# A change to a kernel

A Trainium2 kernel in Tile for eight cores. Each change is traced through the code before it is run; then its result is given, and at the end why.

## The inputs

From the reference program:

~~~python
kernel_name = 'mk_decoder_preln_d1_seqx_r2_2f8133'
~~~

The reference program's inputs, by name, type and shape, before any split over the cores:

~~~text
x: bfloat16 [32, 256, 512]
ctx_1024: bfloat16 [32, 256, 512]
L0_xattn_w_sim: bfloat16 [1536]
L0_xattn_b_sim: bfloat16 [1]
L0_xattn_W_qv: bfloat16 [2048, 512]
L0_xattn_b_qv: bfloat16 [512]
L0_ffn_W_r: bfloat16 [512, 512]
L0_ffn_W_k: bfloat16 [512, 512]
L0_ffn_W_v: bfloat16 [512, 512]
L0_ffn_mu_r: bfloat16 [512]
L0_ffn_mu_k: bfloat16 [512]
~~~

## The kernel

This version passes the check below.

~~~python
import math
import concourse.bass as bass
import concourse.tile as tile
from concourse import mybir
from concourse.libnrt import PhysicalAddress, get_dma_mask_from_physical, logical_to_physical_core_id
BF = mybir.dt.bfloat16
F32 = mybir.dt.float32
ALU = mybir.AluOpType
ACTF = mybir.ActivationFunctionType
AX = mybir.AxisListType
NB = 4
LATE = 7.25
PENALTY = 1.0
P = 128
D = 512
H = 16
HD = 32
SC = 1.0 / math.sqrt(HD)
SHIFT = 45.0
SAFE = 1.015
ALL = ("core_a", "core_b", "hbm")
def input_shard_spec():
    return {"x": (ALL, None, None), "ctx_1024": (ALL, None, None)}
class Tmp:
    def __init__(self, pool, shape, dtype, tag, bufs):
        self.args, self.tag, self.bufs, self.tile = (pool, shape, dtype), tag, bufs, None
        self.users, self.index = [], None
    def get(self):
        if self.tile is None:
            pool, shape, dtype = self.args
            self.tile = pool.tile(shape, dtype, name=self.tag, bufs=self.bufs)
        return self.tile
    def __getitem__(self, k):
        return self.get()[k]
class Plan:
    def __init__(self, start):
        self.ops, self.writer, self.readers, self.start = [], {}, {}, start
    def op(self, eng, us, reads, writes, tiles, fn, other=None, late=0.0):
        n = len(self.ops)
        deps = set()
        for k in list(reads) + list(writes):
            if k in self.writer:
                deps.add(self.writer[k])
        for k in writes:
            deps.update(self.readers.pop(k, ()))
            self.writer[k] = n
        for k in reads:
            self.readers.setdefault(k, []).append(n)
        for t in tiles:
            t.users.append(n)
        deps.discard(n)
        self.ops.append(dict(eng=eng, us=us, deps=deps, tiles=tiles, fn=fn, late=late, ways=[(eng, us, fn)] + ([other] if other else [])))
    def run(self):
        ops = self.ops
        succ = [[] for _ in ops]
        for n, o in enumerate(ops):
            for d in o["deps"]:
                succ[d].append(n)
        path = [0.0] * len(ops)
        for n in reversed(range(len(ops))):
            path[n] = ops[n]["us"] + max([path[m] + 0.19 for m in succ[n]], default=0.0)
        prio = [path[n] - ops[n]["late"] for n in range(len(ops))]
        end = [None] * len(ops)
        missing = [len(o["deps"]) for o in ops]
        ready = [0.0] * len(ops)
        todo = {n for n in range(len(ops)) if not missing[n]}
        free = dict(self.start)
        slots, order = {}, []
        def slot_time(n):
            want = {}
            for x in ops[n]["tiles"]:
                if x.index is None:
                    want[x.tag] = want.get(x.tag, 0) + 1
            t = 0.0
            for tag, k in want.items():
                bufs = max(x.bufs for x in ops[n]["tiles"] if x.tag == tag)
                frees = slots.get(tag)
                if frees is None:
                    frees = slots[tag] = [0.0] * bufs
                done = sorted(f for f in frees if f is not None)
                if len(done) < k:
                    return None
                t = max(t, done[k - 1])
            return t
        while len(order) < len(ops):
            best = None
            for n in todo:
                s = slot_time(n)
                if s is None:
                    continue
                r = max(ready[n], s)
                w = min(ops[n]["ways"], key=lambda w: max(r, free[w[0]]) + w[1] + (PENALTY if w is not ops[n]["ways"][0] else 0.0))
                key = (max(r, free[w[0]]), -prio[n], n)
                if best is None or key < best[0]:
                    best = key, w
            assert best is not None, "tile slots deadlock"
            (t, _, n), way = best
            o = ops[n]
            o["eng"], o["us"], o["fn"] = way
            todo.discard(n)
            end[n] = free[o["eng"]] = t + o["us"]
            for x in o["tiles"]:
                fr = slots[x.tag]
                if x.index is None:
                    x.index = fr.index(min(f for f in fr if f is not None))
                    fr[x.index], x.left, x.last = None, len(x.users), 0.0
                x.left, x.last = x.left - 1, max(x.last, end[n])
                if not x.left:
                    fr[x.index] = x.last + 0.1
            order.append(n)
            for m in succ[n]:
                lag = (0.0 if o["eng"] == "pe" else 0.06) if ops[m]["eng"] == o["eng"] else 0.19
                ready[m] = max(ready[m], end[n] + lag)
                missing[m] -= 1
                if not missing[m]:
                    todo.add(m)
        for n in order:
            ops[n]["fn"]()
        return max(end)
def kernel(tc, ins, outs):
    nc = tc.nc
    x, ctx = ins["x"], ins["ctx_1024"]
    out = outs[0]
    groups = [list(range(8))]
    with (
        tc.tile_pool(name="const", bufs=1) as cp,
        tc.tile_pool(name="work", bufs=2) as wp,
        tc.tile_pool(name="small", bufs=4) as sp,
        tc.tile_pool(name="psM", bufs=8, space=bass.MemoryType.PSUM) as psM,
    ):
        xin = [cp.tile([P, 2, D], BF, name=f"xin{b}") for b in range(NB)]
        cin = [cp.tile([P, 2, D], BF, name=f"cin{b}") for b in range(NB)]
        for b in range(NB):
            nc.sync.dma_start(out=xin[b][:], in_=x[b].rearrange("(i p) d -> p i d", p=P))
        rows = cp.tile([20, P], BF, name="rows")
        nc.scalar.dma_start(out=rows[0:12, :], in_=ins["L0_xattn_w_sim"][:].rearrange("(r p) -> r p", p=P))
        nc.scalar.dma_start(out=rows[12:16, :], in_=ins["L0_ffn_mu_r"][:].rearrange("(r p) -> r p", p=P))
        nc.scalar.dma_start(out=rows[16:20, :], in_=ins["L0_ffn_mu_k"][:].rearrange("(r p) -> r p", p=P))
        bq = cp.tile([1, D], BF, name="bq")
        nc.scalar.dma_start(out=bq[:], in_=ins["L0_xattn_b_qv"][:].rearrange("(r p) -> r p", r=1))
        bs = cp.tile([1, 1], BF, name="bs")
        nc.scalar.dma_start(out=bs[:], in_=ins["L0_xattn_b_sim"][:].rearrange("(r p) -> r p", r=1))
        wnat = {}
        for w in ("k", "r", "v"):
            wnat[w] = wp.tile([P, 4, D], BF, name="x1b", bufs=3)
            nc.sync.dma_start(out=wnat[w][:], in_=ins[f"L0_ffn_W_{w}"].rearrange("(k p) n -> p k n", p=P))
        for b in range(NB):
            nc.sync.dma_start(out=cin[b][:], in_=ctx[b].rearrange("(i p) d -> p i d", p=P))
        wq = cp.tile([P, 16, D], BF, name="wq")
        wqv = ins["L0_xattn_W_qv"].rearrange("(k p) n -> p k n", p=P)
        for s in range(4):
            nc.sync.dma_start(out=wq[:, 4 * s : 4 * s + 4, :], in_=wqv[:, 4 * s : 4 * s + 4, :])
        ident = cp.tile([P, P], BF, name="ident")
        identf = cp.tile([P, P], F32, name="identf")
        nc.vector.memset(ident[:], 1.0)
        nc.gpsimd.affine_select(out=ident[:], in_=ident[:], pattern=[[1, P]], compare_op=ALU.is_equal, fill=0.0, base=0, channel_multiplier=-1)
        nc.vector.tensor_copy(out=identf[:], in_=ident[:])
        nhalf = cp.tile([P, 2], F32, name="nhalf")
        nc.vector.memset(nhalf[:], -0.5)
        onesr = cp.tile([1, P], BF, name="onesr")
        nc.vector.memset(onesr[:], 1.0)
        onec = cp.tile([P, 1], F32, name="onec")
        nc.vector.memset(onec[:], 1.0)
        mT = cp.tile([P, NB, 256], BF, name="mT")
        nc.vector.memset(mT[:], -SHIFT / SC)
        v1 = [cp.tile([P, 2, H, HD + 1], BF, name=f"v1_{b}") for b in range(NB)]
        for b in range(NB):
            nc.vector.memset(v1[b][:, :, :, HD : HD + 1], 1.0)
        selc = cp.tile([P, 32], F32, name="selc")
        nc.vector.tensor_reduce(out=selc[:], in_=ident[:].rearrange("p (j q) -> p q j", j=4), axis=AX.X, op=ALU.add)
        sel = cp.tile([P, 4, P], BF, name="sel")
        nc.vector.tensor_copy(out=sel[:], in_=selc[:, 0:4].unsqueeze(2).to_broadcast([P, 4, P]))
        negmask = cp.tile([P, 2, 256], F32, name="negmask")
        nc.gpsimd.memset(negmask[:], 0.0)
        nc.gpsimd.affine_select(out=negmask[:], in_=negmask[:], pattern=[[128, 2], [-1, 256]], compare_op=ALU.is_ge, fill=-1e30, base=0, channel_multiplier=1)
        cols = cp.tile([P, 20], F32, name="cols")
        colb = cp.tile([P, 20], BF, name="colb")
        pt = psM.tile([P, 4, 256], BF, name="pm")
        nc.tensor.transpose(pt[:, 0, 0:20], rows[:], ident[0:20, 0:20])
        nc.vector.tensor_copy(out=cols[:], in_=pt[:, 0, 0:20])
        nc.vector.tensor_copy(out=colb[:], in_=pt[:, 0, 0:20])
        bqb = cp.tile([P, D], F32, name="bqb")
        pm = psM.tile([P, 512], F32, name="pm")
        nc.tensor.matmul(pm[:], lhsT=onesr[:], rhs=bq[:], start=True, stop=True)
        nc.scalar.copy(out=bqb[:], in_=pm[:])
        def copy(eng, dst, src):
            if eng == "act":
                nc.scalar.copy(out=dst, in_=src)
            else:
                nc.vector.tensor_copy(out=dst, in_=src)
        def transpose8(dst, src, eng=("act", "act"), whole=False):
            pt = psM.tile([P, 4, 256], BF, name="pm")
            for i in range(2):
                for c in range(4):
                    nc.tensor.transpose(pt[:, c, i * P : (i + 1) * P], src(i, c), ident[:])
                if not whole:
                    copy(eng[i], dst[:, :, i * P : (i + 1) * P], pt[:, :, i * P : (i + 1) * P])
            if whole:
                copy(eng[0], dst, pt[:])
        def ln_rstd(var, rs):
            nc.gpsimd.tensor_scalar(out=rs, in0=var, scalar1=1e-5, scalar2=None, op0=ALU.add)
            nc.gpsimd.tensor_tensor(out=rs, in0=rs, in1=nhalf[:, 0 : rs.shape[1]] if len(rs.shape) == 2 else nhalf[:].unsqueeze(1).to_broadcast([P, 2, 2]), op=ALU.pow)
        def ln_apply(src, dst, mv, rs, i):
            nc.vector.tensor_scalar(out=dst, in0=src, scalar1=mv[:, i, 0:1], scalar2=rs[:, i : i + 1], op0=ALU.subtract, op1=ALU.mult)
        def layernorm(src, dst):
            mv = sp.tile([P, 2, 2], F32, name="mv", bufs=6)
            rs = sp.tile([P, 2], F32, name="rs", bufs=6)
            for i in range(2):
                st = sp.tile([P, 6], F32, name="st")
                nc.vector.bn_stats(out=st[:], in_=src[:, i, :])
                nc.vector.bn_aggr(out=mv[:, i, :], in_=st[:])
            ln_rstd(mv[:, :, 1], rs[:])
            for i in range(2):
                ln_apply(src[:, i, :], dst[:, i, :], mv, rs, i)
        xT = [cp.tile([P, 4, 256], BF, name=f"xT{b}") for b in range(NB)]
        mv1 = cp.tile([P, NB, 2, 2], F32, name="mv1")
        rs1 = cp.tile([P, NB, 2], F32, name="rs1")
        for b in range(NB):
            for i in range(2):
                st = sp.tile([P, 6], F32, name="st")
                nc.vector.bn_stats(out=st[:], in_=xin[b][:, i, :])
                nc.vector.bn_aggr(out=mv1[:, b, i, :], in_=st[:])
            if b % 2:
                ln_rstd(mv1[:, b - 1 : b + 1, :, 1], rs1[:, b - 1 : b + 1])
        r2 = cp.tile([P, 2 * NB], F32, name="r2")
        rsf = rs1[:].rearrange("p b i -> p (b i)")
        nc.vector.tensor_tensor(out=r2[:], in0=rsf, in1=rsf, op=ALU.mult)
        nc.vector.tensor_tensor(out=r2[:], in0=r2[:], in1=mv1[:].rearrange("p b i s -> p (b i) s")[:, :, 1], op=ALU.mult)
        nc.vector.tensor_scalar(out=r2[:], in0=r2[:], scalar1=SAFE, scalar2=None, op0=ALU.is_le)
        ch = psM.tile([P, 512], F32, name="pm")
        nc.tensor.matmul(ch[0:1, 0 : 2 * NB], lhsT=onec[:], rhs=r2[:], start=True, stop=True)
        flag = cp.tile([1, 1], mybir.dt.int32, name="flag")
        fsum = cp.tile([1, 1], F32, name="fsum")
        nc.vector.tensor_reduce(out=fsum[:], in_=ch[0:1, 0 : 2 * NB], axis=AX.X, op=ALU.add)
        nc.vector.tensor_copy(out=flag[:], in_=fsum[:])
        nsafe = nc.values_load(flag[0:1, 0:1], engines=[mybir.EngineType.PE, mybir.EngineType.DVE], min_val=0, max_val=2 * NB * P)
        wT = {w: cp.tile([P, 4, D], BF, name=f"wT_{w}") for w in ("k", "r", "v")}
        xn = [wp.tile([P, 2, D], BF, name=("th", "ot")[b // 2]) for b in range(NB)]
        for b in range(NB):
            for i in range(2):
                ln_apply(xin[b][:, i, :], xn[b][:, i, :], mv1[:, b], rs1[:, b], i)
            transpose8(xT[b][:], lambda i, c: xn[b][:, i, c * P : (c + 1) * P], eng=("act", "dve"), whole=False)
        def values(b):
            for i in range(2):
                nc.gpsimd.tensor_copy(out=v1[b][:, i, :, 0:HD], in_=xn[b][:, i, :].rearrange("p (h e) -> p h e", h=H))
        ctxT = [cp.tile([P, 4, 256], BF, name=f"ctxT{b}") for b in range(NB)]
        with tc.If(nsafe < 2 * NB * P):
            for b in range(NB):
                mq = sp.tile([P, 2, 4, 32], F32, name="mq", bufs=1)
                nc.vector.memset(mq[:], 0.0)
                for h in range(H):
                    c, j = h // 4, h % 4
                    ps = psM.tile([P, 2, 256], F32, name="pm")
                    xs = xT[b][32 * j : 32 * j + 32, c, :]
                    for i in range(2):
                        nc.tensor.matmul(ps[:, i, :], lhsT=xs[:, i * P : (i + 1) * P], rhs=xs, start=True, stop=True)
                    sm = wp.tile([P, 2, 256], F32, name="df", bufs=1)
                    nc.vector.tensor_tensor(out=sm[:], in0=ps[:], in1=negmask[:], op=ALU.add)
                    nc.vector.tensor_reduce(out=mq[:, :, j, c], in_=sm[:], axis=AX.X, op=ALU.max)
                for i in range(2):
                    pm = psM.tile([P, 512], F32, name="pm")
                    nc.tensor.transpose(pm[:, 0:128], mq[:, i].rearrange("p a b -> p (a b)"), identf[:])
                    nc.vector.tensor_scalar(out=mT[:, b, i * 128 : (i + 1) * 128], in0=pm[:, 0:128], scalar1=-1.0, scalar2=None, op0=ALU.mult)
        gl = [cp.tile([P, 8, D], BF, name=f"gl{i}") for i in range(4)]
        outv = out.rearrange("(r b) (i p) d -> b i p r d", b=NB, p=P)
        plan = Plan(dict(pe=0.0, act=0.0, dve=0.0, pool=0.0, dma=0.0))
        def bank(shape, dtype):
            return Tmp(psM, shape, dtype, "pm", 8)
        def work(shape, name, bufs=2, dtype=BF):
            return Tmp(wp, shape, dtype, name, bufs)
        def small(shape, name, bufs=4, dtype=F32):
            return Tmp(sp, shape, dtype, name, bufs)
        def setup_ops(b):
            op = lambda *a, **k: plan.op(*a, late=LATE * b, **k)
            op("pool", 1.1, [], [("v1", b)], [], lambda: values(b))
            pt = bank([P, 4, 256], BF)
            def tr():
                for c in range(4):
                    for i in range(2):
                        nc.tensor.transpose(pt[:, c, i * P : (i + 1) * P], cin[b][:, i, c * P : (c + 1) * P], ident[:])
            op("pe", 0.6, [], [("ctx", b)], [pt], tr)
            op("act", 0.9, [("ctx", b)], [("ctxT", b)], [pt], lambda: nc.scalar.copy(out=ctxT[b][:], in_=pt[:]), other=("dve", 0.6, lambda: nc.vector.tensor_copy(out=ctxT[b][:], in_=pt[:])))
        def weight_ops():
            for w in ("k", "r", "v"):
                for hf in range(2):
                    pt = bank([P, 4, 256], BF)
                    def tr(w=w, hf=hf, pt=pt):
                        for c in range(4):
                            for i in range(2):
                                nc.tensor.transpose(pt[:, c, i * P : (i + 1) * P], wnat[w][:, 2 * hf + i, c * P : (c + 1) * P], ident[:])
                    def ev(w=w, hf=hf, pt=pt):
                        nc.scalar.mul(out=wT[w][:, :, hf * 256 : hf * 256 + 256], in_=pt[:], mul=0.5 if w == "v" else 1.0)
                    def ev2(w=w, hf=hf, pt=pt):
                        nc.vector.tensor_scalar(out=wT[w][:, :, hf * 256 : hf * 256 + 256], in0=pt[:], scalar1=0.5 if w == "v" else 1.0, scalar2=None, op0=ALU.mult)
                    plan.op("pe", 0.6, [], [("wt", w, hf)], [pt], tr)
                    plan.op("act", 0.9, [("wt", w, hf)], [("wT", w, hf)], [pt], ev, other=("dve", 0.6, ev2))
        def attention_ops(b):
            op = lambda *a, **k: plan.op(*a, late=LATE * b, **k)
            at = work([P, 2, H, HD], "at", 1)
            for c in range(4):
                ps = [Tmp(psM, [P, 512], F32, "pm", 8) for _ in range(4)]
                pT = [work([P, 3, 128], "pT", 8) for _ in range(4)]
                o, rc = bank([P, 2, 4, HD + 1], F32), small([P, 2, 4], "rc")
                def scores(c=c, ps=ps):
                    xs = [xT[b][32 * j : 32 * j + 32, c, :] for j in range(4)]
                    ms = [mT[32 * j : 32 * j + 4, b, :] for j in range(4)]
                    ss = [sel[32 * j : 32 * j + 4, c, :] for j in range(4)]
                    for lo, hi, k in ((0, 256, 0), (256, 384, 128)):
                        for j in range(4):
                            nc.tensor.matmul(ps[j][:, lo:hi], lhsT=xs[j][:, k : k + 128], rhs=xs[j][:, k:256], start=True, stop=False)
                        for j in range(4):
                            nc.tensor.matmul(ps[j][:, lo:hi], lhsT=ss[j], rhs=ms[j][:, k:256], start=False, stop=True)
                op("pe", 0.55, [], [("ps", b, c)], ps, scores)
                for j in range(4):
                    def ex(p=pT[j], q=ps[j]):
                        nc.scalar.activation(out=p[:].rearrange("p k q -> p (k q)"), in_=q[:, 0:384], func=ACTF.Exp, scale=SC)
                    def mask(p=pT[j]):
                        dg = p[:, 0:3:2, :]
                        nc.gpsimd.affine_select(out=dg, in_=dg, pattern=[[0, 2], [1, 128]], compare_op=ALU.is_ge, fill=0.0, base=0, channel_multiplier=-1)
                    op("act", 0.371, [("ps", b, c)], [("e", b, c, j)], [ps[j], pT[j]], ex)
                    op("pool", 0.351, [("e", b, c, j)], [("pT", b, c, j)], [pT[j]], mask)
                for jp in range(2):
                    def values_mm(c=c, jp=jp, o=o, pT=pT):
                        for j in (2 * jp, 2 * jp + 1):
                            for i, kk, kt in ((0, 0, 0), (1, 1, 0), (1, 2, 1)):
                                nc.tensor.matmul(o[:, i, j, :], lhsT=pT[j][:, kk, :], rhs=v1[b][:, kt, 4 * c + j, :], start=(kt == 0), stop=(i == kt))
                    op("pe", 0.25, [("pT", b, c, 2 * jp), ("pT", b, c, 2 * jp + 1), ("v1", b)], [("o", b, c, jp)], [o] + pT[2 * jp : 2 * jp + 2], values_mm)
                def norm(c=c, o=o, rc=rc):
                    nc.vector.reciprocal(out=rc[:], in_=o[:, :, :, HD])
                    nc.vector.tensor_tensor(out=at[:, :, 4 * c : 4 * c + 4, :], in0=o[:, :, :, 0:HD], in1=rc[:].unsqueeze(3).to_broadcast([P, 2, 4, HD]), op=ALU.mult)
                op("dve", 0.58, [("o", b, c, 0), ("o", b, c, 1)], [("at", b, c)], [o, rc, at], norm)
            op("dve", 0.6, [("at", b, c) for c in range(4)], [("x1", b)], [at], lambda: nc.vector.tensor_tensor(out=xin[b][:], in0=xin[b][:], in1=at[:].rearrange("p i h e -> p i (h e)"), op=ALU.add))
        def norm_ops(op, b, nm, src, dst, key):
            for i in range(2):
                st, mv, rs = small([P, 6], "st"), small([P, 2], "mv", 6), small([P, 1], "rs", 6)
                def stats(i=i, st=st, mv=mv):
                    nc.vector.bn_stats(out=st[:], in_=src[:, i, :])
                    nc.vector.bn_aggr(out=mv[:], in_=st[:])
                def root(mv=mv, rs=rs):
                    ln_rstd(mv[:, 1:2], rs[:])
                def apply(i=i, mv=mv, rs=rs):
                    nc.vector.tensor_scalar(out=dst[:, i, :], in0=src[:, i, :], scalar1=mv[:, 0:1], scalar2=rs[:], op0=ALU.subtract, op1=ALU.mult)
                tmp = [t for t in (src,) if isinstance(t, Tmp)]
                op("dve", 0.8, [key(i)], [(nm, "mv", b, i)], [st, mv] + tmp, stats)
                op("pool", 0.95, [(nm, "mv", b, i)], [(nm, "rs", b, i)], [mv, rs], root)
                op("dve", 0.33, [(nm, "rs", b, i)], [(nm, b, i)], [mv, rs, dst] + tmp, apply)
        def turn_ops(op, b, nm, src, dst, off):
            pt = bank([P, 4, 256], BF)
            for i in range(2):
                def tr(i=i):
                    for c in range(4):
                        nc.tensor.transpose(pt[:, c, i * P : (i + 1) * P], src[:, i, c * P : (c + 1) * P], ident[:])
                def ev(i=i):
                    nc.scalar.copy(out=dst[:, :, off + i * P : off + (i + 1) * P], in_=pt[:, :, i * P : (i + 1) * P])
                op("pe", 0.28, [(nm, b, i)], [(nm, "pt", b, i)], [src, pt], tr)
                def ev2(i=i):
                    nc.vector.tensor_copy(out=dst[:, :, off + i * P : off + (i + 1) * P], in_=pt[:, :, i * P : (i + 1) * P])
                op("act", 0.478, [(nm, "pt", b, i)], [(nm + "T", b, i)], [pt, dst], ev, other=("dve", 0.335, ev2))
        x2s = [work([P, 2, D], "x2") for _ in range(NB)]
        def xattn_ops(b):
            op = lambda *a, **k: plan.op(*a, late=LATE * b, **k)
            x1b = work([P, 2, D], "x1b", 3, F32)
            op("pool", 2.07, [("x1", b)], [("x1b", b)], [x1b], lambda: nc.gpsimd.tensor_tensor(out=x1b[:], in0=xin[b][:], in1=bqb[:].unsqueeze(1).to_broadcast([P, 2, D]), op=ALU.add), other=("dve", 1.15, lambda: nc.vector.tensor_tensor(out=x1b[:], in0=xin[b][:], in1=bqb[:].unsqueeze(1).to_broadcast([P, 2, D]), op=ALU.add)))
            enc, encT = work([P, 2, D], "enc"), work([P, 4, 256], "encT")
            norm_ops(op, b, "enc", xin[b], enc, lambda i: ("x1", b))
            turn_ops(op, b, "enc", enc, encT, 0)
            eT = [("encT", b, 0), ("encT", b, 1)]
            encS = work([P, 4, 256], "encS", 1)
            for c in range(4):
                op("dve", 0.26, eT, [("encS", b, c)], [encT, encS], lambda c=c: nc.vector.tensor_scalar(out=encS[:, c, :], in0=encT[:, c, :], scalar1=cols[:, 8 + c : 9 + c], scalar2=cols[:, 4 + c : 5 + c], op0=ALU.mult, op1=ALU.add))
            ch = bank([P, 512], F32)
            def rowdot():
                for i in range(2):
                    for c in range(4):
                        nc.tensor.matmul(ch[:, i : i + 1], lhsT=encT[:, c, i * P : (i + 1) * P], rhs=colb[:, c : c + 1], start=(c == 0), stop=False)
                    nc.tensor.matmul(ch[:, i : i + 1], lhsT=onesr[:], rhs=bs[:], start=False, stop=True)
            sim = bank([P, 512], F32)
            A, An, AT = work([P, 2, 256], "A", 1), work([P, 2, 256], "An", 1), work([P, 2, 256], "AT", 1)
            mx, nmx, sA, rA, m = [small([P, 2], n) for n in ("mx", "nmx", "sA", "rA", "m")]
            ptA = bank([P, 2, 256], BF)
            for i in range(2):
                def simm(i=i):
                    for c in range(4):
                        nc.tensor.matmul(sim[:, i * 256 : i * 256 + 256], lhsT=encS[:, c, i * P : (i + 1) * P], rhs=ctxT[b][:, c, :], start=(c == 0), stop=(c == 3))
                def rowmax(i=i):
                    nc.vector.reduce_max(out=mx[:, i : i + 1], in_=sim[:, i * 256 : i * 256 + 256], axis=AX.X)
                    nc.vector.tensor_scalar(out=nmx[:, i : i + 1], in0=mx[:, i : i + 1], scalar1=-1.0, scalar2=None, op0=ALU.mult)
                def ex(i=i):
                    nc.scalar.activation(out=A[:, i, :], in_=sim[:, i * 256 : i * 256 + 256], func=ACTF.Exp, bias=nmx[:, i : i + 1], accum_out=sA[:, i : i + 1])
                def scale(i=i):
                    nc.vector.reciprocal(out=rA[:, i : i + 1], in_=sA[:, i : i + 1])
                    nc.vector.tensor_scalar(out=An[:, i, :], in0=A[:, i, :], scalar1=rA[:, i : i + 1], scalar2=None, op0=ALU.mult)
                def tr(i=i):
                    for jt in range(2):
                        nc.tensor.transpose(ptA[:, jt, i * P : (i + 1) * P], An[:, i, jt * P : (jt + 1) * P], ident[:])
                op("pe", 0.56, [("encS", b, c) for c in range(4)] + [("ctxT", b)], [("sim", b, i)], [sim, encS], simm)
                op("dve", 0.53, [("sim", b, i)], [("mx", b, i)], [sim, mx, nmx], rowmax)
                op("act", 0.46, [("mx", b, i)], [("A", b, i)], [sim, nmx, A, sA], ex)
                op("dve", 0.4, [("A", b, i)], [("An", b, i)], [A, sA, rA, An], scale)
                op("pe", 0.16, [("An", b, i)], [("ptA", b, i)], [An, ptA], tr)
            op("dve", 0.33, [("ptA", b, 0), ("ptA", b, 1)], [("AT", b)], [ptA, AT], lambda: nc.vector.tensor_copy(out=AT[:], in_=ptA[:]))
            op("pe", 0.15, eT, [("ch", b)], [ch, encT], rowdot)
            op("dve", 0.08, [("ch", b), ("mx", b, 0), ("mx", b, 1)], [("m", b)], [ch, mx, m], lambda: nc.vector.tensor_tensor(out=m[:], in0=ch[:, 0:2], in1=mx[:], op=ALU.add))
            def row():
                for i in range(2):
                    nc.tensor.matmul(ch[0:1, 8 + i * P : 8 + (i + 1) * P], lhsT=m[:, i : i + 1], rhs=identf[:], start=True, stop=True)
            op("pe", 0.4, [("m", b)], [("ch", b)], [m, ch], row)
            nb, er, es, bt, hc = small([1, 2], "nb"), small([1, 256], "er", 2), small([1, 2], "es"), small([P, 2], "bt", 4, BF), small([P, 4], "hc")
            def topmax():
                nc.vector.reduce_max(out=nb[:, 0:1], in_=ch[0:1, 8:264], axis=AX.X)
                nc.vector.tensor_scalar(out=nb[:, 1:2], in0=nb[:, 0:1], scalar1=-1.0, scalar2=None, op0=ALU.mult)
            op("dve", 0.53, [("ch", b)], [("nb", b)], [ch, nb], topmax)
            op("act", 0.46, [("nb", b)], [("er", b)], [ch, nb, er, es], lambda: nc.scalar.activation(out=er[:], in_=ch[0:1, 8:264], func=ACTF.Exp, bias=nb[:, 1:2], accum_out=es[:, 0:1]))
            op("dve", 0.08, [("er", b)], [("es", b)], [es], lambda: nc.vector.reciprocal(out=es[:, 1:2], in_=es[:, 0:1]))
            def column():
                for i in range(2):
                    nc.tensor.matmul(ch[:, 300 + i : 301 + i], lhsT=er[:, i * P : (i + 1) * P], rhs=es[:, 1:2], start=True, stop=True)
            op("pe", 0.1, [("es", b)], [("ch", b)], [er, es, ch], column)
            op("dve", 0.07, [("ch", b)], [("bt", b)], [ch, bt], lambda: nc.vector.tensor_copy(out=bt[:], in_=ch[:, 300:302]))
            def context():
                for c in range(4):
                    for i in range(2):
                        nc.tensor.matmul(ch[:, 304 + c : 305 + c], lhsT=enc[:, i, c * P : (c + 1) * P], rhs=bt[:, i : i + 1], start=(i == 0), stop=(i == 1))
            op("pe", 0.15, [("bt", b), ("enc", b, 0), ("enc", b, 1)], [("ch", b)], [enc, bt, ch], context)
            op("dve", 0.07, [("ch", b)], [("hc", b)], [ch, hc], lambda: nc.vector.tensor_copy(out=hc[:], in_=ch[:, 304:308]))
            hqT, prod, w1 = work([P, 4, 256], "hqT", 1), work([P, 4, 256], "prod", 1), work([P, 4, D], "w1", 1)
            for c in range(4):
                op("act", 0.52, [("hc", b)], [("w4", b, c)], [hc, w1], lambda c=c: nc.scalar.mul(out=w1[:, c, :], in_=wq[:, 12 + c, :], mul=hc[:, c : c + 1]), other=("dve", 0.33, lambda c=c: nc.vector.tensor_scalar(out=w1[:, c, :], in0=wq[:, 12 + c, :], scalar1=hc[:, c : c + 1], scalar2=None, op0=ALU.mult)))
                op("dve", 0.335, [("w4", b, c)], [("w1", b, c)], [w1], lambda c=c: nc.vector.tensor_tensor(out=w1[:, c, :], in0=w1[:, c, :], in1=wq[:, c, :], op=ALU.add))
            for cc in range(2):
                pq = bank([P, 512], F32)
                sl = slice(2 * cc, 2 * cc + 2)
                def attend(cc=cc, pq=pq):
                    for k in range(2):
                        c = 2 * cc + k
                        for jt in range(2):
                            nc.tensor.matmul(pq[:, k * 256 : k * 256 + 256], lhsT=cin[b][:, jt, c * P : (c + 1) * P], rhs=AT[:, jt, :], start=(jt == 0), stop=(jt == 1))
                op("pe", 0.56, [("AT", b)], [("pq", b, cc)], [pq, AT], attend)
                op("act", 0.478, [("pq", b, cc)], [("hqT", b, cc)], [pq, hqT], lambda pq=pq, sl=sl: nc.scalar.copy(out=hqT[:, sl, :], in_=pq[:].rearrange("p (k t) -> p k t", k=2)), other=("dve", 0.6, lambda pq=pq, sl=sl: nc.vector.tensor_copy(out=hqT[:, sl, :], in_=pq[:].rearrange("p (k t) -> p k t", k=2))))
                op("dve", 0.335, [("hqT", b, cc)], [("prod", b, cc)], [hqT, encT, prod], lambda sl=sl: nc.vector.tensor_tensor(out=prod[:, sl, :], in0=encT[:, sl, :], in1=hqT[:, sl, :], op=ALU.mult))
            for i in range(2):
                pf = bank([P, 512], F32)
                need = ([("hqT", b, 0), ("hqT", b, 1)], [("prod", b, 0), ("prod", b, 1)], eT + [("w1", b, c) for c in range(4)])
                for s, f in enumerate((hqT, prod, encT)):
                    def feats(i=i, s=s, f=f, pf=pf):
                        for c in range(4):
                            w = w1[:, c, :] if s == 2 else wq[:, 4 + 4 * s + c, :]
                            nc.tensor.matmul(pf[:], lhsT=f[:, c, i * P : (i + 1) * P], rhs=w, start=(s == 0 and c == 0), stop=(s == 2 and c == 3))
                    op("pe", 1.07, need[s], [("pf", b, i)], [f, pf] + ([w1] if s == 2 else []), feats)
                op("dve", 0.62, [("pf", b, i), ("x1b", b)], [("x2", b, i)], [pf, x1b, x2s[b]], lambda i=i, pf=pf: nc.vector.tensor_tensor(out=x2s[b][:, i, :], in0=pf[:], in1=x1b[:, i, :], op=ALU.add))
        def ffn_ops(b):
            op = lambda *a, **k: plan.op(*a, late=LATE * b, **k)
            x2 = x2s[b]
            h, hT, df = work([P, 2, D], "h", 1), work([P, 4, 260], "hT", 1), work([P, 4, 256], "df", 1)
            norm_ops(op, b, "h", x2, h, lambda i: ("x2", b, i))
            op("pool", 0.05, [], [("hT0", b)], [hT], lambda: nc.gpsimd.memset(hT[:, :, 0:4], 0.0))
            turn_ops(op, b, "h", h, hT, 4)
            op("dve", 0.61, [("hT0", b), ("hT", b, 0), ("hT", b, 1)], [("df", b)], [hT, df], lambda: nc.vector.tensor_tensor(out=df[:], in0=hT[:, :, 4:260], in1=hT[:, :, 3:259], op=ALU.subtract))
            mk, mr = work([P, 4, 256], "mixk"), work([P, 4, 256], "mixr")
            for c in range(4):
                op("dve", 0.4, [("df", b)], [("mk", b, c)], [df, hT, mk], lambda c=c: nc.vector.scalar_tensor_tensor(out=mk[:, c, :], in0=df[:, c, :], scalar=cols[:, 16 + c : 17 + c], in1=hT[:, c, 3:259], op0=ALU.mult, op1=ALU.add))
            for c in range(4):
                op("act", 0.4, [("df", b)], [("mr", b, c)], [df, mr], lambda c=c: nc.scalar.mul(out=mr[:, c, :], in_=df[:, c, :], mul=cols[:, 12 + c : 13 + c]), other=("dve", 0.2, lambda c=c: nc.vector.tensor_scalar(out=mr[:, c, :], in0=df[:, c, :], scalar1=cols[:, 12 + c : 13 + c], scalar2=None, op0=ALU.mult)))
            op("dve", 0.61, [("mr", b, c) for c in range(4)], [("mr", b)], [mr, hT], lambda: nc.vector.tensor_tensor(out=mr[:], in0=mr[:], in1=hT[:, :, 3:259], op=ALU.add))
            ka, th, ot = work([P, 4, 256], "ka", 1), work([P, 2, D], "th"), work([P, 2, D], "ot")
            for cc in range(2):
                pk = bank([P, 512], F32)
                sl = slice(2 * cc, 2 * cc + 2)
                def keys(cc=cc, pk=pk):
                    for q in range(2):
                        for c in range(4):
                            nc.tensor.matmul(pk[:, q * 256 : q * 256 + 256], lhsT=wT["k"][:, c, (2 * cc + q) * P : (2 * cc + q + 1) * P], rhs=mk[:, c, :], start=(c == 0), stop=(c == 3))
                op("pe", 1.1, [("mk", b, c) for c in range(4)] + [("wT", "k", cc)], [("pk", b, cc)], [pk, mk], keys)
                op("act", 0.478, [("pk", b, cc)], [("kr", b, cc)], [pk, ka], lambda pk=pk, sl=sl: nc.scalar.activation(out=ka[:, sl, :], in_=pk[:].rearrange("p (k t) -> p k t", k=2), func=ACTF.Relu))
                op("dve", 0.335, [("kr", b, cc)], [("ka", b, cc)], [ka], lambda sl=sl: nc.vector.tensor_tensor(out=ka[:, sl, :], in0=ka[:, sl, :], in1=ka[:, sl, :], op=ALU.mult))
            for i in range(2):
                pz = bank([P, 512], F32)
                def gates(i=i, pz=pz):
                    for c in range(4):
                        nc.tensor.matmul(pz[:], lhsT=mr[:, c, i * P : (i + 1) * P], rhs=wT["r"][:, c, :], start=(c == 0), stop=(c == 3))
                op("pe", 1.07, [("mr", b), ("wT", "r", 0), ("wT", "r", 1)], [("pz", b, i)], [pz, mr], gates)
                op("act", 0.478, [("pz", b, i)], [("th", b, i)], [pz, th], lambda i=i, pz=pz: nc.scalar.activation(out=th[:, i, :], in_=pz[:], func=ACTF.Tanh, scale=0.5))
            for i in range(2):
                pv = bank([P, 512], F32)
                def vals(i=i, pv=pv):
                    for c in range(4):
                        nc.tensor.matmul(pv[:], lhsT=ka[:, c, i * P : (i + 1) * P], rhs=wT["v"][:, c, :], start=(c == 0), stop=(c == 3))
                def last(i=i, pv=pv):
                    nc.vector.scalar_tensor_tensor(out=ot[:, i, :], in0=th[:, i, :], scalar=1.0, in1=pv[:], op0=ALU.add, op1=ALU.mult)
                    nc.vector.tensor_tensor(out=ot[:, i, :], in0=ot[:, i, :], in1=x2[:, i, :], op=ALU.add)
                op("pe", 1.07, [("ka", b, 0), ("ka", b, 1), ("wT", "v", 0), ("wT", "v", 1)], [("pv", b, i)], [pv, ka], vals)
                op("dve", 1.06, [("pv", b, i), ("th", b, i)], [("ot", b, i)], [pv, th, x2, ot], last)
            def gather():
                land = gl[2 * (b % 2) : 2 * (b % 2) + 2]
                both = [g[:] for g in land]
                if b < 2:
                    with tc.collective(replica_groups=groups, shared_outs=both, sems=2) as col:
                        for i in range(2):
                            inc = col.remote_dma_broadcast_einops(land[i][:], ot[:, i, :], remote_sem=col.sems[i], repeat="R p f -> S p R f")
                            col.wait_inc(col.sems[i], inc, acquire=[land[i][:]])
                            nc.sync.dma_start(out=outv[b, i], in_=land[i][:])
                    return
                with tc.collective(replica_groups=groups, shared_outs=both, sems=3) as col:
                    passed = col.remote_sem_update_broadcast(col.sems[2]).ins
                    for arm in tc.SwitchCoreId([mybir.EngineType.Pool]):
                        logical, parity = arm.logical, arm.node_id_4
                        r = logical % 8
                        phys = [logical_to_physical_core_id(logical - r + k, parity, trn_type="TRN2") for k in range(8)]
                        masks = [get_dma_mask_from_physical(phys[k], phys[0]) for k in range(8)]
                        if r:
                            pa = PhysicalAddress.from_phys(phys[0], node_id=parity)
                            for i in range(2):
                                col.remote_dma(land[i][:, r, :], ot[:, i, :], remote_sem=col.sems[i], pid=pa.pnc, routing_id=pa.rid, dma_engine_mask=masks[r])
                        else:
                            for i in range(2):
                                col.wait_inc(col.sems[i], sum(bin(m).count("1") for m in masks[1:]), acquire=[land[i][:]])
                    col.wait_inc(col.sems[2], passed.remote_sem_inc(), acquire=both)
                    for i in range(2):
                        nc.sync.dma_start(out=outv[b, i, :, 0], in_=ot[:, i, :])
                        nc.sync.dma_start(out=outv[b, i, :, 1:8], in_=land[i][:, 1:8])
            op("pool", 0.2, [("ot", b, 0), ("ot", b, 1)], [("gather", b)], [ot], gather)
            op("dma", 13.0, [("gather", b)], [("out", b)], [ot], lambda: None)
        weight_ops()
        for b in range(NB):
            setup_ops(b)
            attention_ops(b)
            xattn_ops(b)
            ffn_ops(b)
        with tc.manual_schedule(engines={mybir.EngineType.PE, mybir.EngineType.Activation, mybir.EngineType.DVE}):
            print("PLAN", plan.run())
~~~

## The check

Each version is built for the chip and then run in the instruction-level simulator with its race detector on. The run must end, and the outputs must be finite and agree with the reference within bounds. A version can fail by a data race, a semaphore race, a deadlock, NaN or inf, wrong values, a read of memory that it has not written, or a refusal by the build. The simulator fills memory that was never written with NaN and refuses most reads of bytes that still belong to an earlier tile. Tile gives a tile its slot at its first write; tiles of one tag take their slots in the order in which the code first writes them, while other ready work may be reordered; a deadlock over slots is found when the kernel is built.

## Change 1, to the kernel above

~~~diff
--- before.py
+++ after.py
@@ -493,7 +493,7 @@
             def gather():
                 land = gl[2 * (b % 2) : 2 * (b % 2) + 2]
                 both = [g[:] for g in land]
-                if b < 2:
+                if b < 0:
                     with tc.collective(replica_groups=groups, shared_outs=both, sems=2) as col:
                         for i in range(2):
                             inc = col.remote_dma_broadcast_einops(land[i][:], ot[:, i, :], remote_sem=col.sems[i], repeat="R p f -> S p R f")
@@ -518,8 +518,8 @@
                     for i in range(2):
                         nc.sync.dma_start(out=outv[b, i, :, 0], in_=ot[:, i, :])
                         nc.sync.dma_start(out=outv[b, i, :, 1:8], in_=land[i][:, 1:8])
-            op("pool", 0.2, [("ot", b, 0), ("ot", b, 1)], [("gather", b)], [ot], gather)
-            op("dma", 13.0, [("gather", b)], [("out", b)], [ot], lambda: None)
+            op("pool", 3.5, [("ot", b, 0), ("ot", b, 1)], [("gather", b)], [ot], gather)
+            op("dma", 6.6, [("gather", b)], [("out", b)], [ot], lambda: None)
         weight_ops()
         for b in range(NB):
             setup_ops(b)
~~~

### Trace

1. The diff, in order.
 - `if b < 2:` becomes `if b < 0:`. With `b` in 0..3, the broadcast collective (`sems=2`) is never emitted. Batches 0 and 1 take the `sems=3` collective, with `remote_dma`, `gl[0..3]`, `ot` and `outv`.
 - The plan cost of `gather` goes from 0.2 to 3.5 on "pool".
 - The cost of the empty "dma" op goes from 13.0 to 6.6. No shape, PSUM bank or pool tag changes.

2. The cost numbers. Do they open a slot deadlock? `Plan.run` uses them only for `path`, `free` and slot release times. `slot_time` holds an op back only while too few indices are free, and the dependencies in `deps` are unchanged. The order can move: pool ops such as `mask`, `root` and `x1b` now see pool busy for 3.5 after a gather. The plan still acquires slots in the order it emits functions, and `assert best is not None` guards it. `x1b` may move to its DVE alternative, with the same operands, `xin[b]` and `bqb`, in SBUF. Nothing definite fails here.

3. Landing indices by batch: b=0 gives `gl[0:2]`, b=1 gives `gl[2:4]`, b=2 gives `gl[0:2]`, b=3 gives `gl[2:4]`. Each `gl` tile is `[P, 8, D]` in the `bufs=1` const pool. No other line writes `gl`: there is no memset and no load. Its only writers are the two kinds of remote transfer.

4. Who writes `gl` in the version before? For b=0 every core broadcasts with `repeat="R p f -> S p R f"`, so all eight rows of `land[i]` are filled on all eight cores. The wait is `col.wait_inc(col.sems[i], inc, acquire=[land[i][:]])`. Batch 1 does the same for `gl[2:4]`. After that, all four tiles hold finite data on every core.

5. Who writes them now? At b=0 the arm with r=1 executes `col.remote_dma(land[i][:, r, :], ot[:, i, :], ... pid=pa.pnc ...)` with `pa` built from `phys[0]`. Row 1 of core 0 is written. Arm r=4 writes row 4 of core 0, and arm r=7 writes row 7 of core 0. Arm r=0 sends nothing. So core 0 receives rows 1..7 for i=0 and i=1, and cores 1..7 receive no data in any `gl` tile.

6. Core 0 counts and reads. The wait is `sum(bin(m).count("1") for m in masks[1:])` on `col.sems[i]`, over the seven senders, each using `masks[r]`. The readout takes `land[i][:, 1:8]`, exactly the received rows, and row 0 goes straight from `ot`. Core 0 is covered.

7. Reuse on core 0: can b=2's senders overwrite `gl[0]` before b=0's `dma_start` has read it? The tiles are declared through `shared_outs=both`, and the local read is traced by Tile. The peer side rests on the collective's ready signal, whose code is left out. The former b=0 readout followed by b=2's remote write had the same declared operands. No printed line exposes a new race.

8. Semaphores: each collective names three. Every core sends `remote_sem_update_broadcast(col.sems[2])` and waits `passed.remote_sem_inc()`. No arm conditions that send or wait, so every core contributes in all four batches. A new wait cycle is not visible. The internals that allot and clear these semaphores are left out.

9. Cores 1..7 after the switch. Is the readout inside the r=0 arm? The lines `col.wait_inc(col.sems[2], ..., acquire=both)` and `nc.sync.dma_start(out=outv[b, i, :, 1:8], in_=land[i][:, 1:8])` stand outside `for arm in tc.SwitchCoreId`, so all eight cores execute them. On core 1 at b=0, i=0 the source is 128 partitions x 7 rows x 512 bf16 elements of `gl[0]`. By step 5 nothing on core 1 has written those bytes. The semaphore wait brings a count, not data, and `acquire=both` only orders the tile for Tile.

10. Did the earlier version read the same bytes? Yes, at b=2 and b=3 on cores 1..7, but they held the broadcasts of b=0 and b=1. They were stale yet written, so the removed branch also initialised `gl`. The stale rows would be wrong output there, which suggests the comparison uses core 0's result. That does not make a read of unwritten SBUF legal. The simulator's NaN fill would reach `outv` on those cores.

11. Weighing. The read in step 9 happens on every schedule, first at batch 0 or 1, on seven cores. The reuse question in step 7 is only possible and rests on unseen lines. Core 0's values look right. The remaining chance of a pass is that a plain copy of unwritten bytes on an unchecked core goes unnoticed; a report worded as NaN is the near alternative. The forecast is a read of never-written landing memory in `gl`.

Verdict before the run: it reads memory that it has not written, or goes out of bounds (chance of passing: 22 in 100).

### Result

The version read memory that it had not written, or went out of bounds.

~~~text
concourse.bass_interp.WorkerFailure: Worker process crashed during simulation: 2 (exit code 1), 4 (exit code 1), 8 (exit code 1)
Worker 2 raised RuntimeError: Attempt to read data for sbuf tensor gl0_716 (id: 133) accessed memory that's uninitialized
(The other workers' errors are in this exception's `raised`, and on stderr.)
~~~

## Trying a fix

Step 9 found it: `gl_716` is a landing tile, and workers 2, 4 and 8 crashed; only worker 2's error is printed. Rows 1:8 need a local first write ordered before each collective; filling them once covers all four tiles and keeps `if b < 0:`.

~~~diff
--- before.py
+++ after.py
@@ -263,4 +263,6 @@
                     nc.vector.tensor_scalar(out=mT[:, b, i * 128 : (i + 1) * 128], in0=pm[:, 0:128], scalar1=-1.0, scalar2=None, op0=ALU.mult)
         gl = [cp.tile([P, 8, D], BF, name=f"gl{i}") for i in range(4)]
+        for g in gl:
+            nc.vector.memset(g[:, 1:8], 0.0)
         outv = out.rearrange("(r b) (i p) d -> b i p r d", b=NB, p=P)
         plan = Plan(dict(pe=0.0, act=0.0, dve=0.0, pool=0.0, dma=0.0))
~~~

Every row that the readout takes is now written on all cores, and the tiles already exist, so no space is added. The new risk is the zero fill on core 0 against the peers' first writes; `shared_outs=both` likely holds their sends until it is done. The remote sends of batches 0 and 1 must also release `ot` before its slots are reused. Both orders look supported, so a pass is likely. Chance of passing: 84 in 100.

The patched version passed the check.

The run confirms that writing rows 1:8 of every `gl` tile removes the refusal; the patched version was not run on a chip. It only quiets the check: cores 1..7 now output zeros in rows 1..7, and their own `ot` in row 0. The message names `gl0_716`, the tile `gl0`, not `gl_716`. The change is kept, at the cost of four fills. "need a local first write" is too wide: core 0's rows come from peers. What `shared_outs=both` holds was a guess, resting on left-out lines. The readout after the arms could be mended instead.

## Why change 1 failed

The deciding rule is the check's: a `dma_start` that reads an SBUF tile needs bytes of that tile written earlier, and a semaphore count supplies none. Before the change, the broadcasts of batches 0 and 1 protected the readout, since they filled all eight rows of all four tiles on every core before batches 2 and 3 read them.

Harm on a chip is unlikely: in the passing kernel cores 1..7 already output stale rows for b=2 and b=3, so the comparison evidently does not rest on them, and core 0's rows 1..7 are written and waited for. The comparison code is not printed.

The trace in hindsight. Steps 5 and 9 decided it.

Step 2 says the costs serve "only for `path`, `free` and slot release times"; they also set `ready[m]` through `end[n]`, and choose among `ways`.

Step 8 says every core "waits `passed.remote_sem_inc()`"; `wait_inc` by default only declares the count, and the later accesses to `both` wait.

Step 10 says "NaN fill would reach `outv`"; the run refused the read itself.

Step 10's inference that core 0's result is compared remains likely, supported by the patched version passing with zeros on the other cores. Step 7's reuse doubt and step 8's semaphore internals rested on left-out lines; the patched version keeps that reuse and passed in the simulator, which settles nothing for a chip.

To carry over. When a broadcast is replaced by sends to one core, check which cores still execute the readout and whether the removed broadcast was also what first wrote their landing buffers.
